# A change to a kernel

A Trainium2 kernel in Tile. Each change is traced through the code before it is run; then its result is given, and at the end why.

## The inputs

From the reference program:

~~~python
kernel_name = 'mk_prb_d1_jaxref_r4_ecfbfb'
def setup_inputs(seed: int=0):
    np.random.seed(seed)
    _w = jnp.asarray
    def _L0_attn_setup():
        import jax, jax.numpy as jnp
        import numpy as np
        DIM = 512
        HIDDEN = 704
        EPS = 1e-05
        key = jax.random.key(seed)
        ks = jax.random.split(key, 8)
        B, T = (4, 512)
        x = jax.random.normal(ks[0], (B, T, DIM), dtype=jnp.float32)
        Wk = jax.random.normal(ks[1], (HIDDEN, DIM), dtype=jnp.float32) / np.sqrt(DIM)
        Wr = jax.random.normal(ks[2], (HIDDEN, DIM), dtype=jnp.float32) / np.sqrt(DIM)
        Wv = jax.random.normal(ks[3], (DIM, HIDDEN), dtype=jnp.float32) / np.sqrt(HIDDEN)
        time_mix_k = jnp.ones((DIM,), dtype=jnp.float32)
        time_mix_r = jnp.ones((DIM,), dtype=jnp.float32)
        time_decay = jax.random.uniform(ks[4], (HIDDEN,), dtype=jnp.float32, minval=-0.1, maxval=-0.01)
        ln_gamma = jnp.ones((DIM,), dtype=jnp.float32)
        ln_beta = jnp.zeros((DIM,), dtype=jnp.float32)
        return {'x': x, 'time_mix_k': time_mix_k, 'time_mix_r': time_mix_r, 'Wk': Wk, 'Wr': Wr, 'Wv': Wv, 'time_decay': time_decay, 'ln_gamma': ln_gamma, 'ln_beta': ln_beta}
    _L0_attn_in = _L0_attn_setup()
    def _L0_ffn_setup():
        import jax, jax.numpy as jnp
        import numpy as np
        key = jax.random.key(seed)
        k1, k2, k3, k4, k5 = jax.random.split(key, 5)
        B, L, H, N = (2, 512, 512, 2048)
        x = jax.random.normal(k1, (B, L, H), dtype=jnp.float32)
        W0 = jax.random.normal(k2, (N, H), dtype=jnp.float32) * (1.0 / np.sqrt(H))
        bias0 = jax.random.normal(k3, (N,), dtype=jnp.float32) * 0.02
        W1 = jax.random.normal(k4, (H, N), dtype=jnp.float32) * (1.0 / np.sqrt(N))
        bias1 = jax.random.normal(k5, (H,), dtype=jnp.float32) * 0.02
        return {'x': x, 'W0': W0, 'bias0': bias0, 'W1': W1, 'bias1': bias1}
    _L0_ffn_in = _L0_ffn_setup()
    _d = {'L0_attn_x': _L0_attn_in['x'], 'L0_attn_time_mix_k': _L0_attn_in['time_mix_k'], 'L0_attn_time_mix_r': _L0_attn_in['time_mix_r'], 'L0_attn_Wk': _L0_attn_in['Wk'], 'L0_attn_Wr': _L0_attn_in['Wr'], 'L0_attn_Wv': _L0_attn_in['Wv'], 'L0_attn_time_decay': _L0_attn_in['time_decay'], 'L0_attn_ln_gamma': _L0_attn_in['ln_gamma'], 'L0_attn_ln_beta': _L0_attn_in['ln_beta'], 'L0_ffn_W0': _L0_ffn_in['W0'], 'L0_ffn_bias0': _L0_ffn_in['bias0'], 'L0_ffn_W1': _L0_ffn_in['W1'], 'L0_ffn_bias1': _L0_ffn_in['bias1']}
    _x0 = _d['L0_attn_x']
    _d['L0_attn_x'] = jax.random.normal(jax.random.fold_in(jax.random.key(seed), 1), (4, 1024, 512), dtype=_x0.dtype)
    del _x0
    return _d
~~~

## The kernel

This version passes the check below. Parts that the changes do not touch are left out, as marked.

~~~python
from collections import defaultdict
from contextlib import ExitStack
from functools import partial
import concourse.bass as bass
import concourse.tile as tile
from concourse import mybir
from concourse.masks import make_identity
from concourse._compat import with_exitstack
F16 = mybir.dt.float16
F32 = mybir.dt.float32
F32R = mybir.dt.float32r
I32 = mybir.dt.int32
AF = mybir.ActivationFunctionType
ALU = mybir.AluOpType
P = 128
EPS = 1e-5
@with_exitstack
def time_mix_and_gelu_ffn(
    ctx: ExitStack,
    tc: tile.TileContext,
    x: bass.AP,
    mix_k: bass.AP,
# ... lines 23 to 34 left out
):
    nc = tc.nc
    B, T, C = x.shape
    HID = wkT.shape[1]
    N = w0T.shape[1]
    TB = 512
    NS = TB // P
    NC = C // P
    NN = N // P
    Q = 32
    QS = 62
    RAW_OUT = 1
    WV_FIRST = {0: 12, 1: 13, 2: 15, 3: 15, 5: 15}
    S = 4096.0
    MASK = -4096
    OWN = dict(tag="q", bufs=QS)
    NF = HID // P
    H0 = NF * P
    HF = P // 2
    assert HID - H0 == HF and TB == C
    blocks = [(b, t) for b in range(B) for t in range(0, T, TB)]
    LAST = len(blocks) - 1
    def pool(name, bufs, **kw):
        return ctx.enter_context(tc.tile_pool(name=name, bufs=bufs, **kw))
    wide = pool("wide", 1)
    const = pool("const", 1)
    ps_mm = pool("ps_mm", 4, space=bass.MemoryType.PSUM)
    ps_e = pool("ps_e", 4, space=bass.MemoryType.PSUM)
    dram = pool("dram", 1, space=bass.MemoryType.DRAM)
    def part(name, dtype=F32R, tag="q", bufs=QS):
        return wide.tile([P, TB], dtype, tag=tag, name=name, bufs=bufs)
    def temp(name):
        return const.tile([P, TB], F32, tag="s", name=name, bufs=6)
    def small(shape, tag, name, bufs=2):
        return const.tile(shape, F32, tag=tag, name=name, bufs=bufs)
    def bank(name):
        return ps_mm.tile([P, TB], F32, tag="mm", name=name)
    def tokens_of(i, s):
        b, t0 = blocks[i]
        return b, slice(t0 + s * P, t0 + (s + 1) * P)
    def load_x(i, name, amid=()):
        xs = const.tile([P, NS, C], F32, tag="x", name=f"{name}_{i}")
        for s in range(NS):
            for load in amid[s : s + 1]:
                load()
            b, rows = tokens_of(i, s)
            if i == 0 and s == 0 and name == "x":
                half = C // 2
                nc.scalar.dma_start(xs[:, s, half:], x[b, rows, half:])
                nc.sync.dma_start(xs[:, s, :half], x[b, rows, :half])
            else:
                nc.sync.dma_start(xs[:, s, :], x[b, rows, :])
        return xs
    FIRST = 3
    sources = (wkT, wrT)
    raw_w, made = {}, set()
    def load_raw(kind, h):
        w = part(f"w{'kr'[kind]}_{h}", F32)
        raw_w[kind, h] = w.rearrange("p (c k) -> p c k", c=NC)
        src = sources[kind].rearrange("(c p) k -> p c k", p=P)
        nc.sync.dma_start(raw_w[kind, h], src[:, :, h * P : (h + 1) * P])
    ident = part("ident", F32)[:, :P]
    make_identity(nc, ident)
    nhalf = const.tile([P, NS], F32, name="nhalf")
    nc.vector.memset(nhalf, -0.5)
    eps_sb = const.tile([P, 1], F32, name="eps_sb")
    nc.vector.memset(eps_sb, EPS)
    mix_rows = part("mix_rows", F32)[: 2 * NC, :P]
    mix_sb = const.tile([P, 2 * NC], F32, name="mix_sb")
    rest_sb = const.tile([P, 2 * NC], F32, name="rest_sb")
    mk_sb, mr_sb = mix_sb[:, :NC], mix_sb[:, NC:]
    ND = NF + 1
    late_rows = part("late_rows", F32)[: ND + NN, :P]
    nc.gpsimd.memset(late_rows[:, HF:], 0.0)
    late_sb = const.tile([P, ND + NN], F32, name="late_sb")
    w_sb, b0_sb = late_sb[:, :ND], late_sb[:, ND:]
    def rows_of(ap):
        return ap.rearrange("(c p) -> c p", p=P)
    def load_late_rows():
        nc.sync.dma_start(late_rows[:NF], rows_of(decay[:H0]))
        nc.sync.dma_start(
            late_rows[NF:ND, :HF], decay[H0:].rearrange("(c p) -> c p", p=HF)
        )
        nc.sync.dma_start(late_rows[ND:], rows_of(bias0))
    def load_mix_rows():
        nc.scalar.dma_start(mix_rows[:NC], rows_of(mix_k))
        nc.scalar.dma_start(mix_rows[NC:], rows_of(mix_r))
# ... lines 122 to 135 left out
    gamma_sb = const.tile([P, C], F32, name="gamma_sb")
    beta_sb = const.tile([P, C], F32, name="beta_sb")
    b1_sb = const.tile([P, C], F32, name="b1_sb")
    wv_raw, wv = {}, {}
    def load_late_constants():
        for h in range(NF + 1):
            wv_raw[h] = part(f"wvraw_{h}", F32)
        for h in range(NF):
            nc.sync.dma_start(wv_raw[h], wvT[h * P : (h + 1) * P, :])
        for half in range(2):
            nc.sync.dma_start(wv_raw[NF][half * HF : (half + 1) * HF], wvT[H0:, :])
        nc.sync.dma_start(gamma_sb, gamma.partition_broadcast(P))
        nc.sync.dma_start(beta_sb, beta.partition_broadcast(P))
        nc.sync.dma_start(b1_sb, bias1.partition_broadcast(P))
    def split(hi, lo, raw):
        nc.scalar.copy(hi, raw)
        nc.vector.tensor_sub(lo, raw, hi.bitcast(F32))
    G = TB // P
    w0h, w0l, w0ls = {}, {}, {}
    w0l_dram = [dram.tile([P, G, NC, P], F32R, name=f"w0d_{g}") for g in range(NN // G)]
    w0_raw = {}
    def load_w0(g, c, **home):
        w0_raw[c, g] = raw = part(f"w0raw_{g}_{c}", F32, **home)
        nc.sync.dma_start(raw, w0T[c * P : (c + 1) * P, g * TB : (g + 1) * TB])
    def split_w0(g, c):
        w0h[c, g], w0l[c, g] = part(f"w0h_{c}_{g}"), part(f"w0l_{c}_{g}")
        split(w0h[c, g], w0l[c, g], w0_raw.pop((c, g)))
    def store_w0l(g):
        for c in range(NC):
            terms = w0l[c, g].rearrange("p (n k) -> p n k", k=P)
            stores.append((w0l_dram[g][:, :, c, :].bitcast(F32), terms.bitcast(F32)))
    def load_w0l(i, n):
        if i > 1 or i == 1 and n >= G:
            w0ls[i, n] = part(f"w0l_{i}_{n}", tag="w0l", bufs=3)
            g, k = divmod(n, G)
            src = w0l_dram[g][:, k].rearrange("p c k -> p (c k)")
            nc.sync.dma_start(w0ls[i, n].bitcast(F32), src.bitcast(F32))
    w1_dram = [dram.tile([P, 2, C], F32R, name=f"w1d_{n}") for n in range(NN)]
    w1_raw = {}
    stores, late_stores = [], []
    def store_weights():
        while stores:
            nc.sync.dma_start(*stores.pop(0))
    def load_w1_raw(n):
        w1_raw[n] = part(f"w1raw_{n}", F32)
        nc.sync.dma_start(w1_raw[n], w1T[n * P : (n + 1) * P, :])
    def load_w1(i, n):
        if i == LAST and n >= NN - 2:
            parts = [part(f"w1_{i}_{n}_{p}") for p in range(2)]
            for p in range(2):
                nc.sync.dma_start(parts[p].bitcast(F32), w1_dram[n][:, p, :].bitcast(F32))
            return parts
        w1 = wide.tile([P, 2, C], F32R, tag="w1", name=f"w1_{i}_{n}", bufs=2)
        if i == 0:
            split(w1[:, 0, :], w1[:, 1, :], w1_raw.pop(n))
            stores.append((w1_dram[n].bitcast(F32), w1.bitcast(F32)))
        else:
            nc.sync.dma_start(w1.bitcast(F32), w1_dram[n].bitcast(F32))
        return [w1[:, p, :] for p in range(2)]
    kr_dram = {
        (kind, h): [dram.tile([P, TB], F32R, name=f"krd_{kind}_{h}_{p}") for p in range(3)]
        for kind in range(2)
        for h in range(NF)
    }
    half_w = [part(f"half_w_{kind}", tag="half", bufs=2) for kind in range(2)]
    half_w = [w.rearrange("p (c two k) -> p c two k", c=NC, two=2) for w in half_w]
    def truncated(raw, name, home=None):
        u = (home or temp)(name)
        nc.vector.tensor_scalar(u.bitcast(I32), raw.bitcast(I32), MASK, None, ALU.bitwise_and)
        return u
    begun = {}
    def begin_kr(kind, h, home):
        raw = raw_w[kind, h].rearrange("p c k -> p (c k)")
        u = truncated(raw, f"wu_{kind}_{h}", home)
        d = home(f"wd_{kind}_{h}")
        nc.vector.tensor_sub(d, raw, u)
        return u, d
    def split_kr(block, kind, h, **home):
        made.add((kind, h))
        name = f"{kind}_{h}"
        u, d = begun.pop((kind, h), None) or begin_kr(kind, h, temp)
        home = home or dict(tag="kr", bufs=6)
        terms = [part(f"wt_{name}_{p}", **home) for p in range(3)]
        nc.scalar.copy(terms[0], u)
        nc.scalar.activation(terms[1], d, AF.Copy, scale=S)
        nc.vector.scalar_tensor_tensor(terms[2], d, -S, u, ALU.mult, ALU.add)
        later = late_stores if (kind, h) == (1, NF - 1) else stores
        for p in range(3):
            later.append((kr_dram[kind, h][p].bitcast(F32), terms[p].bitcast(F32)))
        return [t.rearrange("p (c k) -> p c k", c=NC) for t in terms]
    def split_half():
        u = truncated(raw_half.rearrange("p two c k -> p (two c k)"), "half_u")
        u = u.rearrange("p (two c k) -> p two c k", two=2, c=NC)
        for kind in range(2):
            nc.scalar.copy(half_w[kind][:, :, 0, :], u[:, kind])
            nc.vector.tensor_sub(half_w[kind][:, :, 1, :], raw_half[:, kind], u[:, kind])
    def split_wv(h):
        raw = wv_raw[h]
        u = truncated(raw, f"vu_{h}")
        d = temp(f"vd_{h}")
        nc.vector.tensor_sub(d, raw, u)
        if h < NF:
            wv[h] = [part(f"wv_{h}_{p}") for p in range(3)]
            nc.scalar.copy(wv[h][0], u)
            nc.scalar.activation(wv[h][1], d, AF.Copy, scale=S)
            nc.vector.scalar_tensor_tensor(wv[h][2], d, -S, u, ALU.mult, ALU.add)
        else:
            wv[h] = [part(f"wv_{h}_{p}") for p in range(2)]
            for p, (top, low) in enumerate(((u, d), (d, u))):
                nc.scalar.activation(wv[h][p][:HF], top[:HF], AF.Copy, scale=-S)
                nc.scalar.activation(wv[h][p][HF:], low[HF:], AF.Copy, scale=-S)
    def load_kr(j, kind, h):
        terms = [part(f"kr_{j}_{kind}_{h}_{p}", tag="kr", bufs=6) for p in range(3)]
        for p in range(3):
            nc.sync.dma_start(terms[p].bitcast(F32), kr_dram[kind, h][p].bitcast(F32))
        return [t.rearrange("p (c k) -> p c k", c=NC) for t in terms]
    def split_x(raw, name):
        u = truncated(raw, f"u{name}")
        h, l, m = (part(f"{p}{name}") for p in "hlm")
        nc.scalar.copy(h, u)
        yield
        nc.vector.tensor_sub(l, raw, u)
        yield
        nc.vector.scalar_tensor_tensor(m, l.bitcast(F32), -S, u, ALU.mult, ALU.add)
        return h, l, m
    xnT = const.tile([P, NC, TB + 1], F32, name="xnT")
    last = const.tile([P, NC, 1], F32, name="last")
    carry = const.tile([P, NF + 1], F32, name="carry")
    def rstd_of(var, name):
        n = var.shape[1]
        r = small([P, n], f"rstd{n}", name)
        nc.gpsimd.tensor_scalar_add(r, var, EPS)
        nc.gpsimd.tensor_tensor(r, r, nhalf[:, :n], ALU.pow)
        return r
    def stats_of(mv, s, src, name):
        st6 = small([P, 6], "st6", name)
        nc.vector.bn_stats(st6, src)
        nc.vector.bn_aggr(mv[:, s, :], st6)
    def normalize(dst, src, mean, rstd):
        nc.vector.tensor_scalar(dst, src, mean, rstd, ALU.subtract, ALU.mult)
    norm = {}
    def norm_stats(i, xs, *ss):
        if 0 in ss:
            norm[i] = small([P, NS, 2], "mv", f"mvx_{i}")
        for s in ss:
            stats_of(norm[i], s, xs[:, s, :], f"stx_{i}_{s}")
        if NS - 1 in ss:
            norm[i] = norm[i], rstd_of(norm[i][:, :, 1], f"rx_{i}")
    def norm_apply(i, xs):
        mv, rstd = norm.pop(i)
        for s in range(NS):
            normalize(xs[:, s, :], xs[:, s, :], mv[:, s, 0:1], rstd[:, s : s + 1])
    def transposed(xn, first=0, end=(P // Q) ** 2):
        src = xn.rearrange("p s (c i a) -> p s c i a", c=NC, a=Q)
        dst = xnT[:, :, 1:].rearrange("p c (s j b) -> p s c j b", s=NS, b=Q)
        for k in range(first, end):
            j, i = divmod(k, P // Q)
            nc.vector.transpose(
                dst[i * Q : (i + 1) * Q, :, :, j, :],
                src[j * Q : (j + 1) * Q, :, :, i, :],
            )
    x16s, xks, xrs = {}, {}, {}
    def half_tile(name):
        return const.tile([P, TB], F16, tag="h16", name=name, bufs=NS)
    def x16(i, c):
        x16s[i, c] = half_tile(f"x16_{i}_{c}")
        nc.scalar.copy(x16s[i, c], xnT[:, c, 1:])
    parts_now = {}
    def scaled_now(i, c):
        parts_now[i, c] = [temp(f"x{k}_{i}_{c}") for k in "kr"]
        for kind, dst in enumerate(parts_now[i, c]):
            j = kind * NC + c
            nc.scalar.activation(
                dst, xnT[:, c, 1:], AF.Identity, scale=rest_sb[:, j : j + 1]
            )
    def mixed(i, c):
        t0 = blocks[i][1]
# ... lines 313 to 328 left out
    def split_xk(i, c):
        xks[i, c] = yield from split_x(xks[i, c], f"k_{i}_{c}")
    def split_xr(i, c):
        xrs[i, c] = yield from split_x(xrs[i, c], f"r_{i}_{c}")
    def ffn_input(i):
        xf = [part(f"xf_{i}_{c}", tag="xf", bufs=4) for c in range(NC)]
        for c in range(NC):
            nc.scalar.copy(xf[c], x16s.pop((i, c)))
        return xf
    def product(dst, w, src, c):
        return nc.tensor.matmul(dst, w[:, c, :], src, start=(c == 0), stop=(c == NC - 1))
    def first_inputs(xs, behind):
        pts = [ps_e.tile([P, TB], F32, tag="pe", name=f"pt_0_{c}") for c in range(NC)]
        idle = bank("idle")
        mix_t, late_t = idle[:, P : P + 2 * NC], idle[:, 2 * P : 2 * P + ND + NN]
        mv = small([P, NS, 2], "mv", "mvx_0")
# ... lines 345 to 350 left out
        def busy(n):
            for _ in range(n):
                nc.tensor.matmul(idle[:, :P], zeros, zeros, start=True, stop=True)
        def stats(s):
            stats_of(mv, s, xs[:, s, :], f"stx_0_{s}")
            rstds[s] = rstd_of(mv[:, s, 1:], f"rx_0_{s}")
        def first_stats():
# ... lines 358 to 370 left out
            rstds[1] = rstd_of(mv[:, 1, 1:], "rx_0_1")
        def normalized(s, cols=slice(0, C)):
            normalize(xs[:, s, cols], xs[:, s, cols], mv[:, s, 0:1], rstds[s])
        def turned(s):
            for c in range(NC):
                nc.tensor.transpose(
                    pts[c][:, s * P : (s + 1) * P], xs[:, s, c * P : (c + 1) * P], ident
                )
        def mixed_first(kind, c, a, b):
# ... lines 380 to 386 left out
            )
            def add(a, b, before):
                return nc.vector.scalar_tensor_tensor(
                    dst[:, a:b], src[:, before], m, scaled_x[:, a:b], ALU.mult, ALU.add
                )
# ... lines 392 to 394 left out
            return scaled, add(a, b, slice(a - 1, b - 1))
        def products(c, cols):
            for h, pk in enumerate(pks):
                product(pk[:, cols], raw_w[0, h], xks[0, c][:, cols], c)
# ... lines 399 to 435 left out
        def first_x16(c):
            x16s[0, c] = half_tile(f"x16_0_{c}")
            nc.scalar.copy(x16s[0, c], pts[c])
            nc.scalar.copy(last[:, c, :], pts[c][:, TB - 1 :])
        return first_x16, pks
    def finished(*steps):
        for work in steps:
            for _ in work or ():
                pass
    def woven(works, jobs):
        def steps():
            for job in jobs:
                yield from job() or ()
                yield
        others = steps()
        while works:
            next(others, None)
            works = [w for w in works if next(w, works) is None]
        finished(others)
    gs, ghs, ks = {}, {}, {}
    def scanned(j, h, hw, dst, src):
        t0 = blocks[j][1]
        nc.vector.tensor_tensor_scan(
            dst[:hw],
            w_sb[:hw, h : h + 1].to_broadcast([hw, TB]),
            src[:hw],
            0.0 if t0 == 0 else carry[:hw, h : h + 1],
            ALU.mult,
            ALU.add,
        )
        if t0 + TB < T:
            nc.gpsimd.tensor_copy(carry[:hw, h : h + 1], dst[:hw, TB - 1 : TB])
    def state_tile(j, h):
        gs[j, h] = part(f"g_{j}_{h}", F32)
        return gs[j, h]
    def gated(j, h, r):
        g = gs[j, h]
        nc.vector.tensor_mul(g, g, r)
        yield
        if j >= RAW_OUT:
            gs[j, h] = yield from split_x(g, f"g_{j}_{h}")
    def gated_half(j, st, r):
        if j >= RAW_OUT:
            g = temp(f"gh_{j}")
            nc.vector.tensor_mul(g[:HF], st[:HF], r)
            yield
            u, l = temp(f"gu_{j}"), temp(f"gl_{j}")
            nc.vector.tensor_scalar(
                u[:HF].bitcast(I32), g[:HF].bitcast(I32), MASK, None, ALU.bitwise_and
            )
            yield
            ghs[j] = part(f"gh_{j}")
            nc.scalar.copy(ghs[j][:HF], u[:HF])
            nc.vector.tensor_sub(l[:HF], g[:HF], u[:HF])
            nc.scalar.copy(ghs[j][HF:], l[:HF])
            return
        def tokens(ap, odd):
            return ap.rearrange("p (s two t) -> p s two t", two=2, t=P)[:, :, odd, :]
        ghs[j] = part(f"gh_{j}", F32)[:, : NS // 2 * P]
        ghs[j] = ghs[j].rearrange("p (s t) -> p s t", t=P)
        for odd in range(2):
            nc.vector.tensor_mul(
                ghs[j][odd * HF : (odd + 1) * HF], tokens(st[:HF], odd), tokens(r, odd)
            )
            yield
    def raw_k(j, h, pk=None):
        if pk is None:
            pk = bank(f"pk_{j}_{h}")
            for c in range(NC):
                product(pk, raw_w[0, h], xks[j, c], c)
        def after():
            rk = temp(f"rk_{j}_{h}")
            nc.scalar.activation(rk, pk, AF.Relu)
            yield
            scanned(j, h, P, state_tile(j, h), rk)
        return after
    def raw_r(j, h):
        pr = bank(f"pr_{j}_{h}")
        for c in range(NC):
            state["pr"] = product(pr, raw_w[1, h], xrs[j, c], c)
        def after():
            yield from gated(j, h, pr)
        return after
    def raw_halves(j):
# ... lines 520 to 534 left out
        def after():
            both = temp(f"kr_{j}")
            nc.scalar.copy(both, sums[0])
            nc.vector.tensor_add(both, both, sums[1])
            rk, st = temp(f"rk_{j}_{NF}"), temp(f"st_{j}_{NF}")
            nc.scalar.activation(rk[:HF], both[:HF], AF.Relu)
            yield
            scanned(j, NF, HF, st, rk)
            yield from gated_half(j, st, both[HF:])
        return after
    def three_pass(j, kind, h):
        xs = xks if kind == 0 else xrs
        w = ks.pop((j, kind, h))
        pa, pb = bank(f"pa_{j}_{kind}_{h}"), bank(f"pb_{j}_{kind}_{h}")
# ... lines 549 to 559 left out
        def after():
            a, y = temp(f"a_{j}_{kind}_{h}"), temp(f"y_{j}_{kind}_{h}")
            nc.scalar.activation(a, pa, AF.Copy, scale=1.0 + 1.0 / S)
            nc.vector.scalar_tensor_tensor(y, pb, -1.0 / S, a, ALU.mult, ALU.add)
            if kind == 0:
                nc.scalar.activation(y, y, AF.Relu)
                yield
                scanned(j, h, P, state_tile(j, h), y)
            else:
                yield from gated(j, h, y)
        return after
    def half_pass(j, kind):
        xs = xks if kind == 0 else xrs
# ... lines 573 to 583 left out
        def after():
            a, y = temp(f"a_{j}_{kind}_{NF}"), temp(f"y_{j}_{kind}_{NF}")
            nc.scalar.copy(a[:HF], pa[HF:])
            nc.vector.tensor_add(y[:HF], pa[:HF], a[:HF])
            if kind == 0:
                nc.scalar.activation(y[:HF], y[:HF], AF.Relu)
                yield
                ks[j] = temp(f"st_{j}_{NF}")
                scanned(j, NF, HF, ks[j], y)
            else:
                yield from gated_half(j, ks.pop(j), y[:HF])
        return after
    pos, zs = {}, {}
    def out_full(i, s):
        pos[s] = bank(f"po_{i}_{s}")
        for h in range(NF):
            nc.tensor.matmul(
                pos[s],
                gs[i, h][:, s * P : (s + 1) * P],
                wv_raw[h],
                start=(h == 0),
                stop=False,
            )
    def out_halves(i, pair):
        for s in pair:
            rows = slice(s % 2 * HF, (s % 2 + 1) * HF)
            for t in range(0, P, HF):
                nc.tensor.matmul(
                    pos[s][t : t + HF],
                    ghs[i][rows, s // 2, t : t + HF],
                    wv_raw[NF][rows],
                    start=False,
                    stop=True,
                )
    def residual(i, s, po):
        mv = small([P, 1, 2], "mv1", f"mvy_{i}_{s}", 4)
        stats_of(mv, 0, po, f"sty_{i}_{s}")
        rstd = rstd_of(mv[:, :, 1], f"ry_{i}_{s}")
        if i >= RAW_OUT:
            yield
        z = zs[i][:, s, :]
        y = temp(f"o_{i}_{s}") if i < RAW_OUT else po
        nc.vector.scalar_tensor_tensor(
            y, po, mv[:, 0, 0:1], gamma_sb, ALU.subtract, ALU.mult
        )
        yield
        nc.vector.scalar_tensor_tensor(y, y, rstd, beta_sb, ALU.mult, ALU.add)
        nc.vector.tensor_add(z, z, y)
    def out_three_pass(i, s):
        cols = slice(s * P, (s + 1) * P)
        pa, pb = bank(f"oa_{i}_{s}"), bank(f"ob_{i}_{s}")
        for h in range(NF):
            for p in range(2):
                nc.tensor.matmul(
                    pa,
                    gs[i, h][p][:, cols],
                    wv[h][p],
                    start=(h == 0 and p == 0),
                    stop=(h == NF - 1 and p == 1),
                )
        for h in range(NF):
            nc.tensor.matmul(pb, gs[i, h][2][:, cols], wv[h][2], start=(h == 0), stop=False)
        for p in range(2):
            nc.tensor.matmul(pb, ghs[i][:, cols], wv[NF][p], start=False, stop=(p == 1))
        def after():
            a, y = temp(f"oa_{i}_{s}"), temp(f"oy_{i}_{s}")
            nc.scalar.activation(a, pa, AF.Copy, scale=1.0 + 1.0 / S)
            nc.vector.scalar_tensor_tensor(y, pb, -1.0 / S, a, ALU.mult, ALU.add)
            yield
            yield from residual(i, s, y)
        return after
    def out_piece(i, s):
        if i >= RAW_OUT:
            return out_three_pass(i, s)
        out_full(i, s)
        if s % 2 == 0:
            return lambda: iter(())
        pair = (s - 1, s)
        out_halves(i, pair)
        def after():
            rests = [residual(i, s, pos.pop(s)) for s in pair]
            for rest in rests:
                next(rest)
            for rest in rests:
                yield
                finished(rest)
        return after
    def rounded(i, s, sum_, cols=slice(0, C), base=None):
        e16 = half_tile(f"e16_{i}_{s}_{cols.start}")[:, : cols.stop - cols.start]
        nc.vector.tensor_add(e16, sum_, (b1_sb if base is None else base)[:, cols])
        return e16
    def finish(i, s, e16, cols=slice(0, C), adder=nc.vector, queue=nc.sync):
        z = zs[i][:, s, :]
        b, rows = tokens_of(i, s)
        adder.tensor_tensor(z[:, cols], z[:, cols], e16, ALU.add)
        queue.dma_start(out[b, rows, cols], z[:, cols])
    def up(i, n):
        pd = bank(f"pd_{i}_{n}")
        g, k = divmod(n, G)
        cols = slice(k * P, (k + 1) * P)
        low = w0ls.pop((i, n), None)
# ... lines 685 to 694 left out
        def after():
            d16 = const.tile([P, TB], F16, tag="d16", name=f"d16_{i}_{n}")
            nc.scalar.activation(d16, pd, AF.Gelu, bias=b0_sb[:, n : n + 1])
            if i == LAST and n >= NN - 2:
                d = part(f"d_{i}_{n}")
            else:
                d = part(f"d_{i}_{n}", tag="d", bufs=3)
            nc.scalar.copy(d, d16)
            return d
        return after
    def down(n, s, d, w1, first=0, end=NN, sum_=None, cols=slice(0, C)):
        for p in range(2):
            nc.tensor.matmul(
                pe[s] if sum_ is None else sum_,
                d[:, s * P : (s + 1) * P],
                w1[p][:, cols],
                start=(n == first and p == 0),
                stop=(n == end - 1 and p == 1),
            )
    def end_by_columns(s, chunks, base):
        first = NN - len(chunks)
        for half in range(2):
            cols = slice(half * C // 2, (half + 1) * C // 2)
            sum_ = bank(f"end_{s}_{half}")[:, : C // 2]
            for n, operands in chunks:
                down(n, s, *operands, first=first, sum_=sum_, cols=cols)
            finish(LAST, s, rounded(LAST, s, sum_, cols, base), cols)
    AHEAD = 2
# ... lines 723 to 733 left out
        for kind, src in enumerate(sources):
# ... lines 735 to 742 left out
    def several(fn, *calls):
        for args in calls:
            fn(*args)
    engines = {e.engine for e in (nc.tensor, nc.vector, nc.scalar, nc.sync)}
    with tc.manual_schedule(engines=engines):
        for kind in range(2):
# ... lines 749 to 761 left out
        several(split_w0, (1, 0), (1, 1))
        several(split_kr, (1, 0, 0), (1, 1, 0))
        finished(gated_last())
        waiting = []
        for n in range(AHEAD):
            waiting.append((up(0, n)(), w1s[n]))
            split_w0(1, 2 + n)
        store_weights()
# ... lines 770 to 772 left out
    with tc.manual_schedule(engines=engines):
        for i in range(len(blocks)):
            j = i + 1
            tail = 4 if i == LAST else 0
            by_columns = range(NS // 2, NS) if tail else ()
            pieces, bg, early = defaultdict(list), defaultdict(list), defaultdict(list)
            behind_w1 = defaultdict(list)
            def put(n, fn, *args):
                bg[n].append(lambda: fn(*args))
            def fetch_kr(block, kind, h):
                if (kind, h) not in made:
                    ks[block, kind, h] = split_kr(block, kind, h, **OWN)
                else:
                    ks[block, kind, h] = load_kr(block, kind, h)
            def fetch_x():
                state["x"] = load_x(j, "x")
            def fetch_residual():
                zs[i] = load_x(i, "xres")
            def stats(*ss):
                norm_stats(j, state["x"], *ss)
            def turn(first, end):
                transposed(state["x"], first, end)
            full_at = [0, 1, 2, 3, 4, 7, 8, 9, 10, 11]
            half_at, out_at = [5, 6], [12, 13, 14, 15]
            if i == LAST:
                full_at = [0, 1, 2, 2, 3, 4, 5, 6, 7, 8]
                half_at, out_at = [3, 4], [9, 10, 10, 11]
            def piece(n, *work):
                pieces[n].append(work)
            if i == 0:
                state["x"] = x_next
# ... lines 804 to 808 left out
                for c in range(NC):
                    put(2 + c - (c == 0), split_w0, 2, c)
                    put(c // 2, load_w0, 3, c)
                    put(5 + c, split_w0, 3, c)
                put(1, stats, *range(NS))
                put(3, lambda: norm_apply(j, state["x"]))
                for n, *which in (
                    (0, 1, 2), (1, 0, 1), (1, 1, 3), (3, 0, 2), (5, 0, 3), (7, 0, 4), (7, 1, 1)
                ):
                    if which in ([1, 2], [1, 3]):
                        behind_w1[n].append(lambda w=which: split_kr(1, *w, **OWN))
                    else:
                        put(n, split_kr, 1, *which)
                put(4, turn, 0, 1)
                put(5, turn, 1, 5)
                put(7, turn, 5, 10)
                put(8, turn, 10, 11)
                put(9, turn, 11, 16)
                put(9, load_late_constants)
                put(12, split_half)
                for g in range(NN // G):
                    put(11 + (g or NN // G), store_w0l, g)
                put(15, store_weights)
                mix_at = (11, 12, 13, 15)
            else:
                order = [(0, h) for h in range(NF)] + [(1, h) for h in range(NF)]
                for k, (kind, h) in enumerate(order):
                    if k == NF:
                        for half in range(2):
                            piece(half_at[half], half_pass, i, half)
                    piece(full_at[k], three_pass, i, kind, h)
                    if (kind, h) not in made:
                        put(1, fetch_kr, i, kind, h)
                    elif k > 1:
                        put(full_at[k - 2], fetch_kr, i, kind, h)
                xr_at = {1: (2, 3, 4, 5), LAST: (1, 2, 2, 3)}.get(i, (2, 2, 3, 3))
                for c, n in enumerate(xr_at):
                    put(n, split_xr, i, c)
                if j <= LAST:
                    put(2, fetch_x)
                    for s in range(NS):
                        put(3 + s // 2 if i == 1 else 4, stats, s)
                    put(5, lambda: norm_apply(j, state["x"]))
                    turns = (4, 4, 4, 4) if i == 1 else (4, 5, 4, 3)
                    for k in range(sum(turns)):
                        unit = next(n for n in range(4) if k < sum(turns[: n + 1]))
                        put(6 + unit, turn, k, k + 1)
                mix_at = (10, 12, 13, 14)
            for s, n in enumerate(out_at):
                piece(n, out_piece, i, s)
            put(11 if j <= LAST else 2, fetch_residual)
            if j <= LAST:
                for c in range(NC):
                    put((10, 10, 11, 12)[c], x16, j, c)
                for c, n in enumerate(mix_at):
                    early[n].append((j, c))
                    put(n, mixed, j, c)
                    put(n + (n == 10), split_xk, j, c)
                for h, n in {0: WV_FIRST, 1: {NF - 1: 11}}.get(i, {}).items():
                    put(n, split_wv, h)
                put(13, fetch_kr, j, 0, 0)
                put(14, fetch_kr, j, 0, 1)
            pe = [ps_e.tile([P, C], F32, tag="pe", name=f"pe_{i}_{s}") for s in range(NS)]
            for n in range(NN):
                ahead = n + AHEAD
                if ahead == NN and j <= LAST:
                    xf = next_xf
                nxt = (i, ahead) if ahead < NN else (j, ahead - NN)
                gelu = up(*nxt) if nxt[0] <= LAST else None
                works = [follow() for follow in followers]
                works = [w for w in works if next(w, works) is None]
                several(scaled_now, *early[n])
                if i == 0 or n == out_at[0] or (n > out_at[0] and i < RAW_OUT):
                    finished(*works)
                    works = []
                followers = []
                if gelu:
                    d = gelu()
                if ahead + 1 == NN and j <= LAST:
                    next_xf = ffn_input(j)
                if n < NN - tail:
                    operands = waiting.pop(0)
                    for s in range(NS):
                        down(n, s, *operands, end=NN - tail if s in by_columns else NN)
                if gelu and i > 0:
                    waiting.append((d, load_w1(*nxt)))
                two_on = (i, ahead + 2) if ahead + 2 < NN else (j, ahead + 2 - NN)
                if two_on[0] <= LAST:
                    load_w0l(*two_on)
                jobs = [
                    lambda s=s: finish(i - 1, s, e16s[s])
                    for s in (2 * n, 2 * n + 1)
                    if s < len(e16s)
                ]
                for work, *args in pieces[n]:
                    followers.append(work(*args))
                if i == 0 and ahead + 2 < NN:
                    load_w1_raw(ahead + 2)
                woven(works, jobs + bg[n])
                if i == 0:
                    waiting.append((d, load_w1(*nxt)))
                    for job in behind_w1[n]:
                        job()
                if (i, n) == (1, 6):
                    stores.extend(late_stores)
                store_weights()
            if not tail:
                e16s = [rounded(i, s, pe[s]) for s in range(NS)]
    finished(*[follow() for follow in followers])
    with tc.manual_schedule(engines={nc.tensor.engine, nc.vector.engine}):
        chunks = list(zip(range(NN - tail, NN), waiting))
        bases = {}
        for s in by_columns:
            bases[s] = temp(f"base_{s}")
            nc.vector.tensor_add(bases[s], pe[s], b1_sb)
        for s in range(NS):
            if s in by_columns:
                end_by_columns(s, chunks, bases[s])
                continue
            if s == 0:
                for some in (chunks[:-1], chunks[-1:]):
                    for whole in range(NS):
                        if whole not in by_columns:
                            for n, operands in some:
                                down(n, whole, *operands)
            e16 = rounded(LAST, s, pe[s])
            finish(LAST, s, e16, adder=nc.gpsimd, queue=nc.scalar)
_TRANSPOSED = {"L0_attn_Wk", "L0_attn_Wr", "L0_attn_Wv", "L0_ffn_W0", "L0_ffn_W1"}
_INS = [
# ... lines 938 to 951 left out
def kernel(**inputs):
# ... lines 953 to 957 left out
    for name in _INS:
# ... lines 959 to 961 left out
        args.append(
            nc.dram_tensor(
# ... lines 964 to 967 left out
    args.append(nc.dram_tensor("out", shape, F32, kind="ExternalOutput").ap())
# ... lines 969 to 973 left out
~~~

## The check

Each version is built for the chip and then run in the instruction-level simulator with its race detector on. The run must end, and the outputs must be finite and agree with the reference within bounds. A version can fail by a data race, a semaphore race, a deadlock, NaN or inf, wrong values, a read of memory that it has not written, or a refusal by the build. The simulator fills memory that was never written with NaN and refuses most reads of bytes that still belong to an earlier tile. Tile gives a tile its slot at its first write; tiles of one tag take their slots in the order in which the code first writes them, while other ready work may be reordered; a deadlock over slots is found when the kernel is built. The race detector takes semaphore waits and drains, with what follows from them, as order. Queue order serves between TensorE's matmuls and transposes, except in the row-tile case below; on another engine it does not order a compute instruction's write after an earlier compute instruction's read, whatever the distance. It also counts as data races, when nothing orders them, two engines on one PSUM bank and 32-partition quadrant, reads included; two matmuls from different row tiles of one tiling mode into one bank and quadrant; and two Pool instructions in which different Q7 cores both read or both write the same 16 partitions, the cores being counted from each operand's start partition. A wait on an engine's compute instruction covers its earlier compute instructions. Most reads of SBUF or PSUM bytes last written under another tensor's name are refused, padding included.

## Change 1, to the kernel above

~~~diff
--- before.py
+++ after.py
@@ -43,8 +43,9 @@
     NN = N // P
     Q = 32
     QS = 62
-    RAW_OUT = 1
-    WV_FIRST = {0: 12, 1: 13, 2: 15, 3: 15, 5: 15}
+    WV_AT = {0: 10, 1: 11, 2: 11, 3: 12, 4: 12, 5: 13}
+    G_AT = (1, 1, 3, 7, 12)
+    R_AT = {1: 1, 2: 2, 3: 3, 4: 5}
     S = 4096.0
     MASK = -4096
     OWN = dict(tag="q", bufs=QS)
@@ -88,11 +89,13 @@
     FIRST = 3
     sources = (wkT, wrT)
     raw_w, made = {}, set()
+    def raw_source(kind, h):
+        src = sources[kind].rearrange("(c p) k -> p c k", p=P)
+        return src[:, :, h * P : (h + 1) * P]
     def load_raw(kind, h):
         w = part(f"w{'kr'[kind]}_{h}", F32)
         raw_w[kind, h] = w.rearrange("p (c k) -> p c k", c=NC)
-        src = sources[kind].rearrange("(c p) k -> p c k", p=P)
-        nc.sync.dma_start(raw_w[kind, h], src[:, :, h * P : (h + 1) * P])
+        nc.sync.dma_start(raw_w[kind, h], raw_source(kind, h))
     ident = part("ident", F32)[:, :P]
     make_identity(nc, ident)
     nhalf = const.tile([P, NS], F32, name="nhalf")
@@ -193,7 +196,7 @@
             nc.sync.dma_start(w1.bitcast(F32), w1_dram[n].bitcast(F32))
         return [w1[:, p, :] for p in range(2)]
     kr_dram = {
-        (kind, h): [dram.tile([P, TB], F32R, name=f"krd_{kind}_{h}_{p}") for p in range(3)]
+        (kind, h): [dram.tile([P, TB], F32R, name=f"krd_{kind}_{h}_{p}") for p in range(2)]
         for kind in range(2)
         for h in range(NF)
     }
@@ -215,14 +218,14 @@
         name = f"{kind}_{h}"
         u, d = begun.pop((kind, h), None) or begin_kr(kind, h, temp)
         home = home or dict(tag="kr", bufs=6)
-        terms = [part(f"wt_{name}_{p}", **home) for p in range(3)]
-        nc.scalar.copy(terms[0], u)
-        nc.scalar.activation(terms[1], d, AF.Copy, scale=S)
-        nc.vector.scalar_tensor_tensor(terms[2], d, -S, u, ALU.mult, ALU.add)
-        later = late_stores if (kind, h) == (1, NF - 1) else stores
-        for p in range(3):
+        terms = [part(f"wt_{name}_{p}", **home) for p in range(2)]
+        nc.scalar.activation(terms[0], d, AF.Copy, scale=S)
+        nc.vector.scalar_tensor_tensor(terms[1], d, -S, u, ALU.mult, ALU.add)
+        later = late_stores if kind == 1 and h > 0 else stores
+        for p in range(2):
             later.append((kr_dram[kind, h][p].bitcast(F32), terms[p].bitcast(F32)))
-        return [t.rearrange("p (c k) -> p c k", c=NC) for t in terms]
+        terms = [t.rearrange("p (c k) -> p c k", c=NC) for t in terms]
+        return [raw_w[kind, h].bitcast(F32R), *terms]
     def split_half():
         u = truncated(raw_half.rearrange("p two c k -> p (two c k)"), "half_u")
         u = u.rearrange("p (two c k) -> p two c k", two=2, c=NC)
@@ -235,8 +238,7 @@
         d = temp(f"vd_{h}")
         nc.vector.tensor_sub(d, raw, u)
         if h < NF:
-            wv[h] = [part(f"wv_{h}_{p}") for p in range(3)]
-            nc.scalar.copy(wv[h][0], u)
+            wv[h] = [raw.bitcast(F32R), *(part(f"wv_{h}_{p}") for p in range(1, 3))]
             nc.scalar.activation(wv[h][1], d, AF.Copy, scale=S)
             nc.vector.scalar_tensor_tensor(wv[h][2], d, -S, u, ALU.mult, ALU.add)
         else:
@@ -246,9 +248,11 @@
                 nc.scalar.activation(wv[h][p][HF:], low[HF:], AF.Copy, scale=-S)
     def load_kr(j, kind, h):
         terms = [part(f"kr_{j}_{kind}_{h}_{p}", tag="kr", bufs=6) for p in range(3)]
-        for p in range(3):
-            nc.sync.dma_start(terms[p].bitcast(F32), kr_dram[kind, h][p].bitcast(F32))
-        return [t.rearrange("p (c k) -> p c k", c=NC) for t in terms]
+        chunks = [t.rearrange("p (c k) -> p c k", c=NC) for t in terms]
+        nc.sync.dma_start(chunks[0].bitcast(F32), raw_source(kind, h))
+        for p in range(2):
+            nc.sync.dma_start(terms[p + 1].bitcast(F32), kr_dram[kind, h][p].bitcast(F32))
+        return chunks
     def split_x(raw, name):
         u = truncated(raw, f"u{name}")
         h, l, m = (part(f"{p}{name}") for p in "hlm")
@@ -283,8 +287,13 @@
             norm[i] = norm[i], rstd_of(norm[i][:, :, 1], f"rx_{i}")
     def norm_apply(i, xs):
         mv, rstd = norm.pop(i)
+        shift = mv[:, :, 0]
+        nc.vector.scalar_tensor_tensor(shift, shift, -1.0, rstd, ALU.mult, ALU.mult)
         for s in range(NS):
-            normalize(xs[:, s, :], xs[:, s, :], mv[:, s, 0:1], rstd[:, s : s + 1])
+            one = slice(s, s + 1)
+            nc.scalar.activation(
+                xs[:, s, :], xs[:, s, :], AF.Identity, bias=shift[:, one], scale=rstd[:, one]
+            )
     def transposed(xn, first=0, end=(P // Q) ** 2):
         src = xn.rearrange("p s (c i a) -> p s c i a", c=NC, a=Q)
         dst = xnT[:, :, 1:].rearrange("p c (s j b) -> p s c j b", s=NS, b=Q)
@@ -472,32 +481,45 @@
         g = gs[j, h]
         nc.vector.tensor_mul(g, g, r)
         yield
-        if j >= RAW_OUT:
+        if j > 0:
             gs[j, h] = yield from split_x(g, f"g_{j}_{h}")
+    RAW_S = 2
+    RAW_T = RAW_S * P
+    first_g, first_tops = {}, []
+    def split_first_g(h):
+        src = gs[0, h][:, RAW_T:]
+        u = temp(f"gu_0_{h}")[:, RAW_T:]
+        nc.vector.tensor_scalar(u.bitcast(I32), src.bitcast(I32), MASK, None, ALU.bitwise_and)
+        if h % 2 == 0:
+            first_tops.append(part(f"hg_0_{h}"))
+        low = part(f"lg_0_{h}")
+        top = first_tops[h // 2][:, h % 2 * RAW_T :][:, : TB - RAW_T]
+        l, m = low[:, : TB - RAW_T], low[:, RAW_T:]
+        nc.scalar.copy(top, u)
+        nc.vector.tensor_sub(l, src, u)
+        nc.vector.scalar_tensor_tensor(m, l.bitcast(F32), -S, u, ALU.mult, ALU.add)
+        first_g[h] = top, l, m
     def gated_half(j, st, r):
-        if j >= RAW_OUT:
-            g = temp(f"gh_{j}")
-            nc.vector.tensor_mul(g[:HF], st[:HF], r)
-            yield
-            u, l = temp(f"gu_{j}"), temp(f"gl_{j}")
-            nc.vector.tensor_scalar(
-                u[:HF].bitcast(I32), g[:HF].bitcast(I32), MASK, None, ALU.bitwise_and
-            )
-            yield
-            ghs[j] = part(f"gh_{j}")
-            nc.scalar.copy(ghs[j][:HF], u[:HF])
-            nc.vector.tensor_sub(l[:HF], g[:HF], u[:HF])
-            nc.scalar.copy(ghs[j][HF:], l[:HF])
-            return
-        def tokens(ap, odd):
-            return ap.rearrange("p (s two t) -> p s two t", two=2, t=P)[:, :, odd, :]
-        ghs[j] = part(f"gh_{j}", F32)[:, : NS // 2 * P]
-        ghs[j] = ghs[j].rearrange("p (s t) -> p s t", t=P)
-        for odd in range(2):
-            nc.vector.tensor_mul(
-                ghs[j][odd * HF : (odd + 1) * HF], tokens(st[:HF], odd), tokens(r, odd)
-            )
-            yield
+        t0 = 0 if j > 0 else RAW_T
+        ghs[j] = part(f"gh_{j}")
+        if t0 > 0:
+            ghs["raw"] = part("gh_raw", F32)[:, :P]
+            for odd in range(2):
+                cols = slice(odd * P, (odd + 1) * P)
+                nc.vector.tensor_mul(
+                    ghs["raw"][odd * HF : (odd + 1) * HF], st[:HF, cols], r[:, cols]
+                )
+        g = temp(f"gh_{j}")[:, t0:]
+        nc.vector.tensor_mul(g[:HF], st[:HF, t0:], r[:, t0:])
+        yield
+        u, l = temp(f"gu_{j}")[:, t0:], temp(f"gl_{j}")[:, t0:]
+        nc.vector.tensor_scalar(
+            u[:HF].bitcast(I32), g[:HF].bitcast(I32), MASK, None, ALU.bitwise_and
+        )
+        yield
+        nc.scalar.copy(ghs[j][:HF, t0:], u[:HF])
+        nc.vector.tensor_sub(l[:HF], g[:HF], u[:HF])
+        nc.scalar.copy(ghs[j][HF:, t0:], l[:HF])
     def raw_k(j, h, pk=None):
         if pk is None:
             pk = bank(f"pk_{j}_{h}")
@@ -604,13 +626,13 @@
                 start=(h == 0),
                 stop=False,
             )
-    def out_halves(i, pair):
+    def out_halves(pair):
         for s in pair:
             rows = slice(s % 2 * HF, (s % 2 + 1) * HF)
             for t in range(0, P, HF):
                 nc.tensor.matmul(
                     pos[s][t : t + HF],
-                    ghs[i][rows, s // 2, t : t + HF],
+                    ghs["raw"][rows, t : t + HF],
                     wv_raw[NF][rows],
                     start=False,
                     stop=True,
@@ -619,10 +641,11 @@
         mv = small([P, 1, 2], "mv1", f"mvy_{i}_{s}", 4)
         stats_of(mv, 0, po, f"sty_{i}_{s}")
         rstd = rstd_of(mv[:, :, 1], f"ry_{i}_{s}")
-        if i >= RAW_OUT:
+        raw = i == 0 and s < RAW_S
+        if not raw:
             yield
         z = zs[i][:, s, :]
-        y = temp(f"o_{i}_{s}") if i < RAW_OUT else po
+        y = temp(f"o_{i}_{s}") if raw else po
         nc.vector.scalar_tensor_tensor(
             y, po, mv[:, 0, 0:1], gamma_sb, ALU.subtract, ALU.mult
         )
@@ -631,18 +654,21 @@
         nc.vector.tensor_add(z, z, y)
     def out_three_pass(i, s):
         cols = slice(s * P, (s + 1) * P)
+        t0 = 0 if i > 0 else RAW_T
+        tops = slice(s * P - t0, (s + 1) * P - t0)
+        terms = [gs[i, h] if i > 0 else first_g[h] for h in range(NF)]
         pa, pb = bank(f"oa_{i}_{s}"), bank(f"ob_{i}_{s}")
         for h in range(NF):
             for p in range(2):
                 nc.tensor.matmul(
                     pa,
-                    gs[i, h][p][:, cols],
+                    terms[h][p][:, tops],
                     wv[h][p],
                     start=(h == 0 and p == 0),
                     stop=(h == NF - 1 and p == 1),
                 )
         for h in range(NF):
-            nc.tensor.matmul(pb, gs[i, h][2][:, cols], wv[h][2], start=(h == 0), stop=False)
+            nc.tensor.matmul(pb, terms[h][2][:, tops], wv[h][2], start=(h == 0), stop=False)
         for p in range(2):
             nc.tensor.matmul(pb, ghs[i][:, cols], wv[NF][p], start=False, stop=(p == 1))
         def after():
@@ -653,13 +679,13 @@
             yield from residual(i, s, y)
         return after
     def out_piece(i, s):
-        if i >= RAW_OUT:
+        if i > 0 or s >= RAW_S:
             return out_three_pass(i, s)
         out_full(i, s)
         if s % 2 == 0:
             return lambda: iter(())
         pair = (s - 1, s)
-        out_halves(i, pair)
+        out_halves(pair)
         def after():
             rests = [residual(i, s, pos.pop(s)) for s in pair]
             for rest in rests:
@@ -776,7 +802,6 @@
             tail = 4 if i == LAST else 0
             by_columns = range(NS // 2, NS) if tail else ()
             pieces, bg, early = defaultdict(list), defaultdict(list), defaultdict(list)
-            behind_w1 = defaultdict(list)
             def put(n, fn, *args):
                 bg[n].append(lambda: fn(*args))
             def fetch_kr(block, kind, h):
@@ -812,19 +837,16 @@
                     put(5 + c, split_w0, 3, c)
                 put(1, stats, *range(NS))
                 put(3, lambda: norm_apply(j, state["x"]))
-                for n, *which in (
-                    (0, 1, 2), (1, 0, 1), (1, 1, 3), (3, 0, 2), (5, 0, 3), (7, 0, 4), (7, 1, 1)
-                ):
-                    if which in ([1, 2], [1, 3]):
-                        behind_w1[n].append(lambda w=which: split_kr(1, *w, **OWN))
-                    else:
-                        put(n, split_kr, 1, *which)
+                for h in range(1, NF):
+                    put(2 * h - 1, split_kr, 1, 0, h)
+                for h, n in enumerate(G_AT):
+                    put(n, split_first_g, h)
                 put(4, turn, 0, 1)
                 put(5, turn, 1, 5)
                 put(7, turn, 5, 10)
                 put(8, turn, 10, 11)
                 put(9, turn, 11, 16)
-                put(9, load_late_constants)
+                put(8, load_late_constants)
                 put(12, split_half)
                 for g in range(NN // G):
                     put(11 + (g or NN // G), store_w0l, g)
@@ -838,7 +860,7 @@
                             piece(half_at[half], half_pass, i, half)
                     piece(full_at[k], three_pass, i, kind, h)
                     if (kind, h) not in made:
-                        put(1, fetch_kr, i, kind, h)
+                        put(R_AT[h], fetch_kr, i, kind, h)
                     elif k > 1:
                         put(full_at[k - 2], fetch_kr, i, kind, h)
                 xr_at = {1: (2, 3, 4, 5), LAST: (1, 2, 2, 3)}.get(i, (2, 2, 3, 3))
@@ -864,7 +886,7 @@
                     early[n].append((j, c))
                     put(n, mixed, j, c)
                     put(n + (n == 10), split_xk, j, c)
-                for h, n in {0: WV_FIRST, 1: {NF - 1: 11}}.get(i, {}).items():
+                for h, n in (WV_AT if i == 0 else {}).items():
                     put(n, split_wv, h)
                 put(13, fetch_kr, j, 0, 0)
                 put(14, fetch_kr, j, 0, 1)
@@ -878,7 +900,7 @@
                 works = [follow() for follow in followers]
                 works = [w for w in works if next(w, works) is None]
                 several(scaled_now, *early[n])
-                if i == 0 or n == out_at[0] or (n > out_at[0] and i < RAW_OUT):
+                if (i == 0 and n < NN - 1) or n == out_at[0]:
                     finished(*works)
                     works = []
                 followers = []
@@ -907,10 +929,9 @@
                 woven(works, jobs + bg[n])
                 if i == 0:
                     waiting.append((d, load_w1(*nxt)))
-                    for job in behind_w1[n]:
-                        job()
-                if (i, n) == (1, 6):
-                    stores.extend(late_stores)
+                elif i == 1 and n > min(R_AT.values()):
+                    stores.extend(late_stores[:2])
+                    del late_stores[:2]
                 store_weights()
             if not tail:
                 e16s = [rounded(i, s, pe[s]) for s in range(NS)]
~~~

### Trace

1. The hunks, in diff order.
 - Constants: `RAW_OUT` and `WV_FIRST` go; `WV_AT`, `G_AT`, `R_AT` come. `QS = 62` stays.
 - `raw_source` is factored out. `kr_dram` keeps two terms, not three.
 - `split_kr` makes two terms and returns `raw_w` as F32R in front. `split_wv` keeps `wv_raw[h]` as term 0, beside two new tiles.
 - `load_kr` reads term 0 from the weight input.
 - `norm_apply` moves to ScalarE with a bias.
 - `split_first_g` is added; `gated_half` gets a raw and a split part.
 - `out_halves`, `residual`, `out_three_pass` and `out_piece` choose raw for s < 2 of block 0.
 - `behind_w1` goes; kind 1, h 1..4 is now split in block 1 at `R_AT`. All of wv is split in block 0.
 - Works are no longer finished early at block 0, n=15. `late_stores` drains two at a time.

2. Arithmetic of the terms. The formula is pa(1+1/S) - pb/S, with x terms (h, l, h-S·l) and w terms (u, S·d, u-S·d), which gives (h+l)(u+d). Term 0 is now the raw bits under F32R, equal to u only if TensorE drops the low 12 bits. The Trainium skill does not say how float32r treats them, so this stays an open risk. The raw bytes come by DMA as F32, as the loaded terms already do.

3. `norm_apply`. `shift` is overwritten with -mean·rstd, then x·rstd + shift. The ScalarE page gives func(scale·in + bias), with [P,1] pointers allowed. `mv` is popped, so no later reader wants the mean. The values are right, and Tile tracks the dependency from VectorE to ScalarE.

4. `split_first_g`. `src` is columns 256..511 of `gs[0, h]`. For h=0 `top` is columns 0..255 of tile 0, for h=1 columns 256..511, and h=4 opens a third tile. `low` holds l in 0..255 and m in 256..511. `out_three_pass(0, 2)` has t0=256 and `tops` 0..128; s=3 has 128..256. Each slice is written before its read at n=14 or 15. The F32R tile m is read only by TensorE. The indices agree.

5. `gated_half` for j=0. `ghs["raw"]` has 128 columns: partitions 0..63 for s=0 and 64..127 for s=1. `out_halves` reads rows s%2 with columns t..t+64, all written. `ghs[0]` has columns 256..511 written in both halves, and `out_three_pass` reads exactly s=2,3. That closes.

6. Late stores. At block 1, (1,1) is split at n=1, (1,2) at n=2, (1,3) at n=3, (1,4) at n=5, two entries each. The drain starts at n=2 and takes (1,1), then (1,2) at n=3, (1,3) at n=4 and (1,4) at n=5, after `woven` has appended it. Block 2 loads them later, and term 0 comes from an input. No unwritten DRAM is read.

7. Tag "kr", six slots. Before the loop four are used; each later split in block 0 takes two, and its stores are issued by `store_weights` in the same trip. The load at n=13 takes three, at n=14 three. In block 1, `three_pass` at n=0 is issued before the load of (0,2). This tag does not stick on the printed lines.

8. Tag "q", 62 slots: does it hold the tiles that block 1 keeps? `split_kr` with OWN in block 1 now serves four weights instead of one, and each raw tile lives on to its `three_pass` at n=8, 9, 10 and 11. Live tiles with a later reader at the end of trip i=1, n=3 are:
 - w0h: 4 groups by 4 chunks, read by every block: 16.
 - wv: five of (raw, 1, 2) is 15, plus 2 for h=5: 17.
 - raw_w (1,1)..(1,4): 4.
 - split terms of (1,1), (1,2), (1,3): 6.
 - xk h, l, m for four c, needed by `three_pass` (0,4) at n=4: 12.
 - g from the followers of n=0,1,2: 3.
 - xr c=0 and c=1, by `xr_at` (2,3,4,5): 6.
 The sum is 64, over 62. Any q tiles from the unseen `mixed` would only add.

9. Test of that count on the old code at the same trip: w0h 16, wv 14 plus wvraw_4, (1,4) terms 3, xk 12, g 3, xr 6, giving 55. The new version is nine higher: two in wv, seven in the kr weights. The old one therefore has room here and the new one has not.

10. Can TensorE run ahead and free xk while VectorE waits? The xk m tiles end with (0,4) at n=4. Its banks come from "mm" with four slots. pa and pb of (0,3) from n=3 are freed by its follower, which runs in trip 4 on ScalarE and VectorE. Both queues are in manual order, and the `split_xr` of trip 3 sits ahead of that follower, waiting for a q slot. At n=4 TensorE takes pd (1,6) and then pa of (0,4): if the two old banks are both still held, that makes four, pb of (0,4) has no bank, and the m tiles are not released. `half_pass` at n=5, which reads `xks` (its body is left out), is further on still. The wait closes on itself.

11. A later trip, as a cross-check. At n=7 xk is gone: w0h 16, wv 17, xr 12, raw plus terms of four kr weights 12, g 5, and gh_1 one more, giving 63. At n=8 the split of g for (1,0) asks for three more, while (1,1) gives back three. The oversubscription is not one isolated trip, so an error of one tile in step 8 would not rescue it.

12. Unseen lines. The matmul bodies of `three_pass` and `half_pass` are left out. That `three_pass` reads all of `ks` and every c of xk follows from the formula of step 2. Lines of the pre-loop are hidden too, but `R_AT` and `made` fix which kr weights reach block 1 unsplit.

13. Weighing. Indices, stores and the new bias are sound, and the float32r reading of raw bits is a possible value risk that would only show in a run. The q tag runs out in block 1, around n=3, with the freeing matmuls likely behind the waiting VectorE and ScalarE work. That is met when the kernel is built, before any value is computed. The forecast is a deadlock over slots.

Verdict before the run: it deadlocks (chance of passing: 22 in 100).

### Result

The version deadlocked.

~~~text
DeadlockException: Deadlock detected!
Tile lk_1_0_1100 (needed by I-1103, InstTensorTensor from kernel.py::261) is waiting for a slot of tag 'q' of pool 'wide' (bufs=62); all of that tag's slots are held by g_0_0_389, g_0_1_394, g_0_2_399, g_0_3_643, g_0_4_820, gh_0_1018, gh_raw_1019, hg_0_0_615, hg_0_2_711, hk_1_0_1099, lg_0_0_616, lg_0_1_622, lg_0_2_712, lg_0_3_887, raw_half_110, w0h_0_0_425, w0h_0_1_458, w0h_0_2_581, w0h_0_3_783, w0h_1_0_429, w0h_1_1_462, w0h_1_2_692, w0h_1_3_837, w0h_2_0_439, w0h_2_1_488, w0h_2_2_746, w0h_2_3_873, w0h_3_0_443, w0h_3_1_505, w0h_3_2_787, w0h_3_3_926, w0l_0_0_426, w0l_0_1_459, w0l_0_2_582, w0l_0_ [cut]
If the tiles on a line above must be live at the same time, raise bufs= for their tag or give some of them another tag.
  line 990, in kernel: with tile.TileContext(nc) as tc:
~~~

## Trying a fix

Tile lk_1_0 belongs to split_xk(1, 0) in block 0, trip 11, before the block counted in step 8. The 62 holders recount as: g 5, gh_0 and gh_raw 2, hg 2, hk_1_0 1, lg 4, raw_half 1, w0h 16; past the cut, likely w0l 16, raw kind-1 weights 4, wvraw 6, wv 2, w1raw 3. The new hg, lg, gh_raw, early wv and unsplit kind-1 tiles set it off. The w0l stores start at n=12, behind the waiting split. Groups 1 to 3 can be stored by their last `up`. Trip 12 would still overflow, so wv 2 to 4 wait for trip 13, after g's last readers. Step 8's 64 in block 1 is the same slip: split each kind-1 weight one trip before use, storing it at once.

~~~diff
--- before.py
+++ after.py
@@ -44,7 +44,7 @@
     Q = 32
     QS = 62
-    WV_AT = {0: 10, 1: 11, 2: 11, 3: 12, 4: 12, 5: 13}
+    WV_AT = {0: 10, 1: 11, 2: 13, 3: 13, 4: 13, 5: 13}
     G_AT = (1, 1, 3, 7, 12)
-    R_AT = {1: 1, 2: 2, 3: 3, 4: 5}
+    R_AT = {1: 7, 2: 8, 3: 9, 4: 10}
     S = 4096.0
     MASK = -4096
@@ -850,5 +850,5 @@
                 put(12, split_half)
                 for g in range(NN // G):
-                    put(11 + (g or NN // G), store_w0l, g)
+                    put((15, 6, 8, 12)[g], store_w0l, g)
                 put(15, store_weights)
                 mix_at = (11, 12, 13, 15)
@@ -930,5 +930,5 @@
                 if i == 0:
                     waiting.append((d, load_w1(*nxt)))
-                elif i == 1 and n > min(R_AT.values()):
+                elif i == 1 and n >= min(R_AT.values()):
                     stores.extend(late_stores[:2])
                     del late_stores[:2]
~~~

In code order the q count should peak near 61 in block 0, trips 12 and 13. In block 1 it reaches 58 at trip 3, at most 62 at trip 4, and 61 at trips 10 and 14. Every wv term precedes n=14, and every kind-1 weight precedes its three_pass. The margin is one slot and rests on left-out lines such as mixed, and the raw float32r terms are still untested in value. A pass is more likely than not. Chance of passing: 72 in 100.

The patched version was refused by the build.

~~~text
DOES NOT COMPILE: [INTERNAL_ERROR] [NCC_INLA001] Unhandled exception with message: === BIR verification failed ===
Reason: Instruction output is consumed by FP32r matmult I-1333 but is not rounded to FP32r
Instruction: I-941
Opcode: DMACopy
Instruction Source: (DMACopy: I-941)Source Kernel "kernel:"File "kernel.py",line 147
Output index: 0
Argument AP:
Access Pattern: [[512,128],[1,512]]
Offset: 0
Memory Location: {wvraw_0_935}@SB<0,36992>(128x2048)#Internal DebugInfo: <wvraw_0_935||[128, 512]>
[cut]
~~~

### A second try, on top of the first

The run shows the first fault gone: the schedule was built, and a value fault that it hid now shows. The DMA I-941 writes wvraw_0 as plain float32 from `wvT`, and matmul I-1333 reads it as FP32r, likely in out_three_pass(0, 2). `raw.bitcast(F32R)` in `split_wv` replaced `nc.scalar.copy(wv[h][0], u)`, which had rounded it. `split_kr` and `load_kr` likewise hand TensorE unrounded input bits. Term 0 must be written as F32R from u, and for kr stored and reloaded like its mates. A new tile costs no slot once raw has been read for u and d: raw gives way to three terms, a net two. As `out_full` reads the wv raws until trip 13, their splits all go there, after it. Late stores then leave three at a time.

~~~diff
--- before.py
+++ after.py
@@ -44,5 +44,5 @@
     Q = 32
     QS = 62
-    WV_AT = {0: 10, 1: 11, 2: 13, 3: 13, 4: 13, 5: 13}
+    WV_AT = {h: 13 for h in range(6)}
     G_AT = (1, 1, 3, 7, 12)
     R_AT = {1: 7, 2: 8, 3: 9, 4: 10}
@@ -197,5 +197,5 @@
         return [w1[:, p, :] for p in range(2)]
     kr_dram = {
-        (kind, h): [dram.tile([P, TB], F32R, name=f"krd_{kind}_{h}_{p}") for p in range(2)]
+        (kind, h): [dram.tile([P, TB], F32R, name=f"krd_{kind}_{h}_{p}") for p in range(3)]
         for kind in range(2)
         for h in range(NF)
@@ -219,12 +219,12 @@
         u, d = begun.pop((kind, h), None) or begin_kr(kind, h, temp)
         home = home or dict(tag="kr", bufs=6)
-        terms = [part(f"wt_{name}_{p}", **home) for p in range(2)]
-        nc.scalar.activation(terms[0], d, AF.Copy, scale=S)
-        nc.vector.scalar_tensor_tensor(terms[1], d, -S, u, ALU.mult, ALU.add)
+        terms = [part(f"wt_{name}_{p}", **home) for p in range(3)]
+        nc.scalar.copy(terms[0], u)
+        nc.scalar.activation(terms[1], d, AF.Copy, scale=S)
+        nc.vector.scalar_tensor_tensor(terms[2], d, -S, u, ALU.mult, ALU.add)
         later = late_stores if kind == 1 and h > 0 else stores
-        for p in range(2):
+        for p in range(3):
             later.append((kr_dram[kind, h][p].bitcast(F32), terms[p].bitcast(F32)))
-        terms = [t.rearrange("p (c k) -> p c k", c=NC) for t in terms]
-        return [raw_w[kind, h].bitcast(F32R), *terms]
+        return [t.rearrange("p (c k) -> p c k", c=NC) for t in terms]
     def split_half():
         u = truncated(raw_half.rearrange("p two c k -> p (two c k)"), "half_u")
@@ -239,5 +239,6 @@
         nc.vector.tensor_sub(d, raw, u)
         if h < NF:
-            wv[h] = [raw.bitcast(F32R), *(part(f"wv_{h}_{p}") for p in range(1, 3))]
+            wv[h] = [part(f"wv_{h}_{p}") for p in range(3)]
+            nc.scalar.copy(wv[h][0], u)
             nc.scalar.activation(wv[h][1], d, AF.Copy, scale=S)
             nc.vector.scalar_tensor_tensor(wv[h][2], d, -S, u, ALU.mult, ALU.add)
@@ -249,9 +250,7 @@
     def load_kr(j, kind, h):
         terms = [part(f"kr_{j}_{kind}_{h}_{p}", tag="kr", bufs=6) for p in range(3)]
-        chunks = [t.rearrange("p (c k) -> p c k", c=NC) for t in terms]
-        nc.sync.dma_start(chunks[0].bitcast(F32), raw_source(kind, h))
-        for p in range(2):
-            nc.sync.dma_start(terms[p + 1].bitcast(F32), kr_dram[kind, h][p].bitcast(F32))
-        return chunks
+        for p in range(3):
+            nc.sync.dma_start(terms[p].bitcast(F32), kr_dram[kind, h][p].bitcast(F32))
+        return [t.rearrange("p (c k) -> p c k", c=NC) for t in terms]
     def split_x(raw, name):
         u = truncated(raw, f"u{name}")
@@ -931,6 +930,6 @@
                     waiting.append((d, load_w1(*nxt)))
                 elif i == 1 and n >= min(R_AT.values()):
-                    stores.extend(late_stores[:2])
-                    del late_stores[:2]
+                    stores.extend(late_stores[:3])
+                    del late_stores[:3]
                 store_weights()
             if not tail:
~~~

Every float32r term is again written rounded by ScalarE or VectorE, or reloaded from such a store, as in the kernel that passed. The q peak stays near 61 at trip 13 of block 0, where raw wv tiles are released before their terms are written. Block 1 keeps its counts, since three terms replace raw and two. Tag kr holds two splits of three. The remaining risks are a second build refusal and the values of the new split path. Chance of passing: 82 in 100.

The patched version passed the check.

The run confirms that the schedule builds and the values agree; the patched version was not run on a chip. It cures both faults for the check, but gives up the two-term `kr_dram` and the raw term 0. The first try's "The margin is one slot" does not fit its own "at most 62 at trip 4": with 62 of 62 slots held none is left. That the counts suffice also rests on left-out lines such as `mixed`, and is borne out only by the build. No run tested the block 1 hunks or the kr hunks alone. "a value fault" is false: the build refused an unrounded operand.

## Why change 1 failed

The check's rule decides: a tile gets its slot at its first write, in code order, so one waiting write under a manual schedule holds back the stores behind it that would free slots. Before the change 50 tiles were live at that write. The second rule comes from the build's message: a float32r matmul may not read a tile that a DMA fills as plain float32 from a kernel input, as it did wvraw_0; this kernel's reloaded terms, which a DMA brings back from a store of rounded terms, pass. Term 0's `nc.scalar.copy` from `u` had met it.

On a chip. The build stops while the instructions are being ordered, so no program exists and nothing reaches a chip.

The trace in hindsight. The verdict and the tag were right, the place wrong: the build stopped in block 0, n=11, and no step counted the q tag there (step 7 counted only kr). Step 8 decided.

The counts of step 9 hold; that they end in a deadlock, as steps 10 and 11 argue, stays unproven. The first build stopped before block 1, and the patched version moves the weight splits there. A count over 62 in code order is not yet a deadlock while TensorE can run ahead; step 10's "The wait closes on itself" rests on matmul bodies that are left out.

False: step 13's "around n=3" in block 1.

False: step 13's "would only show in a run". Once the slots sufficed, the build refused the raw operand. Step 2's "as the loaded terms already do" missed the difference: those terms had been written rounded before they were stored.

To carry over. When a change adds tiles to a nearly full tag or keeps them longer, count the live tiles at each first write in every block, including those held only by a deferred store, and check which freeing instructions can still run. When it hands a raw tile to a float32r matmul, ask who wrote it rounded.
